# A change to a kernel

A Trainium2 kernel in Tile for eight cores. Each change is traced through the code before it is run; then its result is given, and at the end why.

## The inputs

From the reference program:

~~~python
kernel_name = 'mk_xattn_seq_d2_seqx_r8_6285d1'
~~~

The reference program's inputs, by name, type and shape, before any split over the cores:

~~~text
x: bfloat16 [4, 256, 512]
ctx_4096: bfloat16 [4, 1601, 512]
fside_BxSxS_0: bfloat16 [4, 256, 256]
~~~

## The kernel

This version passes the check below.

~~~python
from concourse import bass, mybir
from concourse.masks import make_identity
F32 = mybir.dt.float32
BF16 = mybir.dt.bfloat16
ACT = mybir.ActivationFunctionType
OP = mybir.AluOpType
BIG = -1.0e30
def input_shard_spec():
    b = (("core_a", "core_b"), None, None)
    return {"x": b, "ctx_4096": b}
def kernel(tc, ins, outs):
    nc = tc.nc
    x, ctx, w = ins["x"], ins["ctx_4096"], ins["fside_BxSxS_0"]
    out = outs[0]
    with (
        tc.sbuf_pool(name="const", bufs=1) as const,
        tc.sbuf_pool(name="work", bufs=2) as work,
    ):
        ident_f = const.tile([128, 128], F32, name="ident_f")
        ident = const.tile([128, 128], BF16, name="ident")
        neg_half = const.tile([128, 128], F32, name="neg_half")
        make_identity(nc, ident_f[:])
        nc.vector.tensor_copy(ident[:], ident_f[:])
        nc.vector.memset(neg_half[:], -0.5)
        c_sb = const.tile([128, 12, 512], BF16, name="c_sb")
        c_tail = const.tile([128, 512], BF16, name="c_tail")
        x_sb = const.tile([128, 2, 512], BF16, name="x_sb")
        w_sb = const.tile([128, 4, 2, 256], BF16, name="w_sb")
        main = ctx[0, 0:1536, :].rearrange("(p k) m -> p k m", k=12)
        nc.sync.dma_start(out=c_tail[0:65, :], in_=ctx[0, 1536:1601, :])
        for j in range(4):
            eng = nc.scalar if j % 2 else nc.sync
            eng.dma_start(out=c_sb[:, 3 * j : 3 * j + 3, :], in_=main[:, 3 * j : 3 * j + 3, :])
        nc.sync.dma_start(out=x_sb[:], in_=x[0].rearrange("(c p) n -> p c n", p=128))
        nc.scalar.dma_start(out=w_sb[:], in_=w.rearrange("b (o p) i -> p b o i", p=128))
        wt = const.tile([128, 4, 2, 256], BF16, name="wt")
        at = const.tile([128, 4, 512], BF16, name="at")
        p_sb = [const.tile([128, 512], BF16, name=f"p{c}") for c in range(2)]
        ks = [(c_sb[:, k, :], 128) for k in range(12)] + [(c_tail[0:65, :], 65)]
        with (
            tc.psum_pool(name="pg", bufs=1) as pg,
            tc.psum_pool(name="pt", bufs=2) as pt,
        ):
            d_sb = const.tile([128, 512], F32, name="d_sb")
            gs = []
            for t in range(4):
                g = pg.tile([128, 512], F32, name=f"g{t}")
                gs.append(g)
                for k, (c, n) in enumerate(ks):
                    nc.tensor.matmul(
                        g[:], c[:, t * 128 : (t + 1) * 128], c, start=(k == 0), stop=(k == 12)
                    )
                nc.vector.tensor_tensor(
                    d_sb[:, t * 128 : (t + 1) * 128], g[:, t * 128 : (t + 1) * 128], ident_f[:], op=OP.mult
                )
            for b in range(4):
                for i in range(2):
                    tp = pt.tile([128, 256], BF16, name="tp")
                    for o in range(2):
                        nc.tensor.transpose(
                            tp[:, o * 128 : (o + 1) * 128], w_sb[:, b, o, i * 128 : (i + 1) * 128], ident[:]
                        )
                    nc.scalar.copy(wt[:, b, i, :], tp[:])
            for t in range(4):
                g = gs[t]
                nc.tensor.matmul(g[:], neg_half[:], d_sb[:], start=False, stop=True, skip_group_check=True)
                m8 = work.tile([128, 8], F32, name="m8")
                r = work.tile([128, 512], BF16, name="r")
                nc.vector.max(out=m8[:], in_=g[:])
                nc.vector.match_replace(out=r[:], in_to_replace=m8[:], in_values=g[:], imm_value=BIG)
                tp = pt.tile([128, 512], BF16, name="tp2")
                for j in range(4):
                    nc.tensor.transpose(
                        tp[:, j * 128 : (j + 1) * 128], r[:, j * 128 : (j + 1) * 128], ident[:]
                    )
                for j in range(4):
                    dst, src = at[:, j, t * 128 : (t + 1) * 128], tp[:, j * 128 : (j + 1) * 128]
                    if j == t:
                        nc.vector.scalar_tensor_tensor(
                            out=dst, in0=src, scalar=BIG / 10, in1=ident[:], op0=OP.is_le, op1=OP.add
                        )
                    else:
                        nc.vector.tensor_scalar(out=dst, in0=src, scalar1=BIG / 10, scalar2=None, op0=OP.is_le)
        mine = const.tile([128, 2, 512], BF16, name="mine")
        every = const.tile([128, 8, 1024], BF16, name="every")
        with tc.psum_pool(name="pp", bufs=1) as pp, tc.psum_pool(name="pz", bufs=1) as pz:
            pts = [[pp.tile([128, 256], F32, name=f"pt{o}{h}") for h in range(2)] for o in range(2)]
            for o in range(2):
                for h in range(2):
                    nc.tensor.matmul(
                        pts[o][h][:], ident[:], x_sb[:, o, h * 256 : (h + 1) * 256], start=True, stop=True
                    )
            for blk in range(8):
                b = blk % 4
                for h in range(2):
                    for o in range(2):
                        xb = work.tile([128, 256], BF16, name="xb")
                        nc.scalar.copy(xb[:], pts[o][h][:])
                        nc.vector.scalar_tensor_tensor(
                            out=p_sb[o][:, h * 256 : (h + 1) * 256], in0=xb[:], scalar=0.01, in1=xb[:],
                            op0=OP.mult, op1=OP.max,
                        )
                zt = work.tile([128, 4, 256], BF16, name="zt")
                for j in range(4):
                    z = pz.tile([128, 256], F32, name=f"z{j}")
                    for i in range(2):
                        nc.tensor.matmul(
                            z[:], p_sb[i][:, j * 128 : (j + 1) * 128], wt[:, b, i, :], start=(i == 0), stop=(i == 1)
                        )
                    nc.vector.tensor_scalar(out=zt[:, j, :], in0=z[:], scalar1=1.0 / 9.0, scalar2=None, op0=OP.mult)
                for h in range(2):
                    for o in range(2):
                        for j in range(4):
                            nc.tensor.matmul(
                                pts[o][h][:],
                                zt[:, j, o * 128 : (o + 1) * 128],
                                at[:, j, h * 256 : (h + 1) * 256],
                                start=False,
                                stop=(j == 3),
                                skip_group_check=True,
                            )
            for o in range(2):
                for h in range(2):
                    nc.vector.tensor_copy(mine[:, o, h * 256 : (h + 1) * 256], pts[o][h][:])
        with tc.collective(replica_groups=[list(range(8))], shared_outs=[every[:]], sems=1) as cc:
            (recv,) = cc.sems
            cc.remote_dma_broadcast_einops(
                every[:], mine[:].rearrange("p o n -> p (o n)"), remote_sem=recv, repeat="R p f -> S p R f"
            )
            cc.wait_inc(recv, 16, acquire=[every[:]])
        for b in range(4):
            nc.sync.dma_start(
                out=out[b].rearrange("(o p) n -> p o n", p=128),
                in_=every[:, 2 * b, :].rearrange("p (o n) -> p o n", o=2),
            )
~~~

## The check

Each version is built for the chip and then run in the instruction-level simulator with its race detector on. The run must end, and the outputs must be finite and agree with the reference within bounds. A version can fail by a data race, a semaphore race, a deadlock, NaN or inf, wrong values, a read of memory that it has not written, or a refusal by the build. The simulator fills memory that was never written with NaN and refuses most reads of bytes that still belong to an earlier tile. Tile gives a tile its slot at its first write; tiles of one tag take their slots in the order in which the code first writes them, while other ready work may be reordered; a deadlock over slots is found when the kernel is built.

## Change 1, to the kernel above

~~~diff
--- before.py
+++ after.py
@@ -1,13 +1,33 @@
+from contextlib import ExitStack
 from concourse import bass, mybir
+from concourse.libnrt import get_dma_mask_from_physical, PhysicalAddress, logical_to_physical_core_id
 from concourse.masks import make_identity
 F32 = mybir.dt.float32
 BF16 = mybir.dt.bfloat16
 ACT = mybir.ActivationFunctionType
 OP = mybir.AluOpType
+POOL = mybir.EngineType.Pool
 BIG = -1.0e30
+NODE = 128
 def input_shard_spec():
     b = (("core_a", "core_b"), None, None)
     return {"x": b, "ctx_4096": b}
+def _target(arm, rank):
+    lg = arm.logical
+    dst = lg - lg % 8 + rank
+    phys = logical_to_physical_core_id(dst % NODE, arm.node_id_4 & 1, trn_type="TRN2")
+    pa = PhysicalAddress.from_phys(phys)
+    assert phys // 8 == arm.pa.phys // 8
+    return pa, get_dma_mask_from_physical(arm.pa.phys, phys)
+def _mask_from(arm, src, dst):
+    lg = arm.logical - arm.logical % 8
+    phys = [
+        logical_to_physical_core_id((lg + r) % NODE, arm.node_id_4 & 1, trn_type="TRN2") for r in (src, dst)
+    ]
+    return get_dma_mask_from_physical(*phys)
+def _arms(tc):
+    for arm in tc.SwitchCoreId([POOL], n=2 * NODE):
+        yield arm, arm.logical % 8
 def kernel(tc, ins, outs):
     nc = tc.nc
     x, ctx, w = ins["x"], ins["ctx_4096"], ins["fside_BxSxS_0"]
@@ -15,121 +35,153 @@
     with (
         tc.sbuf_pool(name="const", bufs=1) as const,
         tc.sbuf_pool(name="work", bufs=2) as work,
+        tc.psum_pool(name="ps", bufs=1) as ps,
+        ExitStack() as stack,
     ):
+        c_sb = const.tile([128, 12, 512], BF16, name="c_sb")
+        c_tail = const.tile([128, 512], BF16, name="c_tail")
+        x_sb = const.tile([128, 2, 512], BF16, name="x_sb")
+        w_sb = const.tile([128, 4, 2, 256], BF16, name="w_sb")
+        at_own = [const.tile([128, 4, 128], BF16, name=f"at_own{t}") for t in range(2)]
+        at_peer = [const.tile([128, 4, 128], BF16, name=f"at_peer{t}") for t in range(2)]
+        mine = const.tile([128, 2, 256], BF16, name="mine")
+        gat = [const.tile([128, 2, 2, 256], BF16, name=f"gat{b}") for b in range(4)]
+        main = ctx[0, 0:1536, :].rearrange("(p k) m -> p k m", k=12)
+        for j in range(4):
+            eng = nc.scalar if j % 2 else nc.sync
+            eng.dma_start(out=c_sb[:, 3 * j : 3 * j + 3, :], in_=main[:, 3 * j : 3 * j + 3, :])
+        nc.sync.dma_start(out=c_tail[0:65, :], in_=ctx[0, 1536:1601, :])
+        h_sp = nc.sync.partition_id() % 2
+        xr = x[0].rearrange("(c p) n -> p c n", p=128)
+        nc.sync.dma_start(out=x_sb[:, :, 0:256], in_=xr[:, :, bass.ds(h_sp * 256, 256)])
+        nc.sync.dma_start(out=x_sb[:, :, 256:512], in_=xr[:, :, bass.ds(256 - h_sp * 256, 256)])
+        nc.scalar.dma_start(out=w_sb[:], in_=w.rearrange("b (o p) i -> p b o i", p=128))
+        h_pe = nc.tensor.partition_id() % 2
         ident_f = const.tile([128, 128], F32, name="ident_f")
         ident = const.tile([128, 128], BF16, name="ident")
         neg_half = const.tile([128, 128], F32, name="neg_half")
         make_identity(nc, ident_f[:])
         nc.vector.tensor_copy(ident[:], ident_f[:])
         nc.vector.memset(neg_half[:], -0.5)
-        c_sb = const.tile([128, 12, 512], BF16, name="c_sb")
-        c_tail = const.tile([128, 512], BF16, name="c_tail")
-        x_sb = const.tile([128, 2, 512], BF16, name="x_sb")
-        w_sb = const.tile([128, 4, 2, 256], BF16, name="w_sb")
-        main = ctx[0, 0:1536, :].rearrange("(p k) m -> p k m", k=12)
-        nc.sync.dma_start(out=c_tail[0:65, :], in_=ctx[0, 1536:1601, :])
+        cc = stack.enter_context(
+            tc.collective(
+                replica_groups=[list(range(8))],
+                shared_outs=[t[:] for t in at_peer] + [t[:] for t in gat],
+                sems=6,
+            )
+        )
+        a_sems, f_sems = cc.sems[0:2], cc.sems[2:6]
+        banks = [f"bank{i}" for i in range(8)]
+        def psum(i, shape, dt=F32):
+            return ps.tile(shape, dt, name=f"ps{i}", tag=banks[i])
+        ks = [(c_sb[:, k, :], 128) for k in range(12)] + [(c_tail[0:65, :], 65)]
+        g = [psum(t, [128, 512]) for t in range(2)]
+        for k, (c, _) in enumerate(ks):
+            for t in range(2):
+                nc.tensor.matmul(
+                    g[t][:], c[:, bass.ds(h_pe * 256 + t * 128, 128)], c, start=(k == 0), stop=(k == 12)
+                )
+        sq = const.tile([128, 12, 512], F32, name="sq")
+        sqt = const.tile([128, 512], F32, name="sqt")
+        nc.gpsimd.memset(sqt[:], 0.0)
         for j in range(4):
-            eng = nc.scalar if j % 2 else nc.sync
-            eng.dma_start(out=c_sb[:, 3 * j : 3 * j + 3, :], in_=main[:, 3 * j : 3 * j + 3, :])
-        nc.sync.dma_start(out=x_sb[:], in_=x[0].rearrange("(c p) n -> p c n", p=128))
-        nc.scalar.dma_start(out=w_sb[:], in_=w.rearrange("b (o p) i -> p b o i", p=128))
+            nc.scalar.square(sq[:, 3 * j : 3 * j + 3, :], c_sb[:, 3 * j : 3 * j + 3, :])
+        nc.scalar.square(sqt[0:65, :], c_tail[0:65, :])
+        acc = sq[:, 0, :]
+        for k in (1, 3, 4, 6, 7, 9, 10):
+            nc.vector.tensor_tensor(sq[:, 0, :], acc, sq[:, k, :], op=OP.add)
+        for k in (5, 8, 11):
+            nc.gpsimd.tensor_tensor(sq[:, 2, :], sq[:, 2, :], sq[:, k, :], op=OP.add)
+        nc.vector.tensor_tensor(sq[:, 0, :], acc, sqt[:], op=OP.add)
+        nc.vector.tensor_tensor(sq[:, 0, :], acc, sq[:, 2, :], op=OP.add)
+        rp = psum(2, [128, 512])
+        nc.tensor.matmul(rp[:], neg_half[:], acc, start=True, stop=True)
+        r_sb = const.tile([128, 512], F32, name="r_sb")
+        nc.scalar.copy(r_sb[:], rp[:])
         wt = const.tile([128, 4, 2, 256], BF16, name="wt")
-        at = const.tile([128, 4, 512], BF16, name="at")
-        p_sb = [const.tile([128, 512], BF16, name=f"p{c}") for c in range(2)]
-        ks = [(c_sb[:, k, :], 128) for k in range(12)] + [(c_tail[0:65, :], 65)]
-        with (
-            tc.psum_pool(name="pg", bufs=1) as pg,
-            tc.psum_pool(name="pt", bufs=2) as pt,
-        ):
-            d_sb = const.tile([128, 512], F32, name="d_sb")
-            gs = []
+        for b in range(4):
+            tp = psum(3 + b % 2, [128, 2, 256], BF16)
+            for i in range(2):
+                for o in range(2):
+                    nc.tensor.transpose(
+                        tp[:, i, o * 128 : (o + 1) * 128], w_sb[:, b, o, i * 128 : (i + 1) * 128], ident[:]
+                    )
+            nc.scalar.copy(wt[:, b, :, :], tp[:])
+        for t in range(2):
+            s_sb = work.tile([128, 512], F32, name="s_sb")
+            m8 = work.tile([128, 8], F32, name="m8")
+            r = work.tile([128, 512], BF16, name="r")
+            nc.vector.tensor_tensor(s_sb[:], g[t][:], r_sb[:], op=OP.add)
+            nc.vector.max(out=m8[:], in_=s_sb[:])
+            nc.vector.match_replace(out=r[:], in_to_replace=m8[:], in_values=s_sb[:], imm_value=BIG)
+            tp = psum(t, [128, 4, 128], BF16)
+            for j in range(4):
+                off = (h_pe * 256 + j * 128) if j < 2 else (256 - h_pe * 256 + (j - 2) * 128)
+                nc.tensor.transpose(tp[:, j, :], r[:, bass.ds(off, 128)], ident[:])
+            nc.vector.tensor_scalar(out=at_own[t][:], in0=tp[:], scalar1=BIG / 10, scalar2=None, op0=OP.is_le)
+            nc.vector.tensor_tensor(at_own[t][:, t, :], at_own[t][:, t, :], ident[:], op=OP.add)
+            for arm, rank in _arms(tc):
+                pa, mask = _target(arm, rank ^ 1)
+                cc.remote_dma(
+                    at_peer[t][:], at_own[t][:], remote_sem=a_sems[t], pid=pa.pnc, routing_id=pa.rid,
+                    dma_engine_mask=mask,
+                )
+            cc.wait_inc(a_sems[t], 16, acquire=[at_peer[t][:]])
+        p_sb = const.tile([128, 2, 512], BF16, name="p_sb")
+        pts = [None] * 4
+        def rhs(t, j):
+            return at_own[t][:, j, :] if t < 2 else at_peer[t - 2][:, (j + 2) % 4, :]
+        for blk in range(8):
+            b = blk % 4
+            zt = work.tile([128, 4, 256], BF16, name="zt")
             for t in range(4):
-                g = pg.tile([128, 512], F32, name=f"g{t}")
-                gs.append(g)
-                for k, (c, n) in enumerate(ks):
-                    nc.tensor.matmul(
-                        g[:], c[:, t * 128 : (t + 1) * 128], c, start=(k == 0), stop=(k == 12)
-                    )
-                nc.vector.tensor_tensor(
-                    d_sb[:, t * 128 : (t + 1) * 128], g[:, t * 128 : (t + 1) * 128], ident_f[:], op=OP.mult
+                cols = slice(t * 128, (t + 1) * 128)
+                if blk == 0:
+                    xb = x_sb[:, :, cols]
+                else:
+                    xt = work.tile([128, 2, 128], BF16, name="xb")
+                    nc.scalar.copy(xt[:], pts[t][:])
+                    xb = xt[:]
+                nc.vector.scalar_tensor_tensor(
+                    out=p_sb[:, :, cols], in0=xb, scalar=0.01, in1=xb, op0=OP.mult, op1=OP.max
                 )
-            for b in range(4):
+                z = psum(4 + t, [128, 256])
                 for i in range(2):
-                    tp = pt.tile([128, 256], BF16, name="tp")
+                    nc.tensor.matmul(z[:], p_sb[:, i, cols], wt[:, b, i, :], start=(i == 0), stop=(i == 1))
+                nc.scalar.mul(zt[:, t, :], z[:], 1.0 / 9.0)
+            if blk == 0:
+                for t in range(4):
+                    pts[t] = psum(t, [128, 2, 128])
                     for o in range(2):
-                        nc.tensor.transpose(
-                            tp[:, o * 128 : (o + 1) * 128], w_sb[:, b, o, i * 128 : (i + 1) * 128], ident[:]
+                        nc.tensor.matmul(
+                            pts[t][:, o, :], ident[:], x_sb[:, o, t * 128 : (t + 1) * 128],
+                            start=(o == 0), stop=True, skip_group_check=True,
                         )
-                    nc.scalar.copy(wt[:, b, i, :], tp[:])
-            for t in range(4):
-                g = gs[t]
-                nc.tensor.matmul(g[:], neg_half[:], d_sb[:], start=False, stop=True, skip_group_check=True)
-                m8 = work.tile([128, 8], F32, name="m8")
-                r = work.tile([128, 512], BF16, name="r")
-                nc.vector.max(out=m8[:], in_=g[:])
-                nc.vector.match_replace(out=r[:], in_to_replace=m8[:], in_values=g[:], imm_value=BIG)
-                tp = pt.tile([128, 512], BF16, name="tp2")
-                for j in range(4):
-                    nc.tensor.transpose(
-                        tp[:, j * 128 : (j + 1) * 128], r[:, j * 128 : (j + 1) * 128], ident[:]
-                    )
-                for j in range(4):
-                    dst, src = at[:, j, t * 128 : (t + 1) * 128], tp[:, j * 128 : (j + 1) * 128]
-                    if j == t:
-                        nc.vector.scalar_tensor_tensor(
-                            out=dst, in0=src, scalar=BIG / 10, in1=ident[:], op0=OP.is_le, op1=OP.add
+            for t in range(4 if blk < 7 else 2):
+                for o in range(2):
+                    for j in range(4):
+                        nc.tensor.matmul(
+                            pts[t][:, o, :], zt[:, j, o * 128 : (o + 1) * 128], rhs(t, j),
+                            start=False, stop=(j == 3), skip_group_check=True,
                         )
-                    else:
-                        nc.vector.tensor_scalar(out=dst, in0=src, scalar1=BIG / 10, scalar2=None, op0=OP.is_le)
-        mine = const.tile([128, 2, 512], BF16, name="mine")
-        every = const.tile([128, 8, 1024], BF16, name="every")
-        with tc.psum_pool(name="pp", bufs=1) as pp, tc.psum_pool(name="pz", bufs=1) as pz:
-            pts = [[pp.tile([128, 256], F32, name=f"pt{o}{h}") for h in range(2)] for o in range(2)]
-            for o in range(2):
-                for h in range(2):
-                    nc.tensor.matmul(
-                        pts[o][h][:], ident[:], x_sb[:, o, h * 256 : (h + 1) * 256], start=True, stop=True
-                    )
-            for blk in range(8):
-                b = blk % 4
-                for h in range(2):
-                    for o in range(2):
-                        xb = work.tile([128, 256], BF16, name="xb")
-                        nc.scalar.copy(xb[:], pts[o][h][:])
-                        nc.vector.scalar_tensor_tensor(
-                            out=p_sb[o][:, h * 256 : (h + 1) * 256], in0=xb[:], scalar=0.01, in1=xb[:],
-                            op0=OP.mult, op1=OP.max,
-                        )
-                zt = work.tile([128, 4, 256], BF16, name="zt")
-                for j in range(4):
-                    z = pz.tile([128, 256], F32, name=f"z{j}")
-                    for i in range(2):
-                        nc.tensor.matmul(
-                            z[:], p_sb[i][:, j * 128 : (j + 1) * 128], wt[:, b, i, :], start=(i == 0), stop=(i == 1)
-                        )
-                    nc.vector.tensor_scalar(out=zt[:, j, :], in0=z[:], scalar1=1.0 / 9.0, scalar2=None, op0=OP.mult)
-                for h in range(2):
-                    for o in range(2):
-                        for j in range(4):
-                            nc.tensor.matmul(
-                                pts[o][h][:],
-                                zt[:, j, o * 128 : (o + 1) * 128],
-                                at[:, j, h * 256 : (h + 1) * 256],
-                                start=False,
-                                stop=(j == 3),
-                                skip_group_check=True,
-                            )
-            for o in range(2):
-                for h in range(2):
-                    nc.vector.tensor_copy(mine[:, o, h * 256 : (h + 1) * 256], pts[o][h][:])
-        with tc.collective(replica_groups=[list(range(8))], shared_outs=[every[:]], sems=1) as cc:
-            (recv,) = cc.sems
-            cc.remote_dma_broadcast_einops(
-                every[:], mine[:].rearrange("p o n -> p (o n)"), remote_sem=recv, repeat="R p f -> S p R f"
-            )
-            cc.wait_inc(recv, 16, acquire=[every[:]])
+        nc.scalar.copy(mine[:, :, 0:128], pts[0][:])
+        nc.vector.tensor_copy(mine[:, :, 128:256], pts[1][:])
+        for arm, rank in _arms(tc):
+            if rank == 0:
+                for b in range(4):
+                    inc = sum(_mask_from(arm, s, 0).bit_count() for s in (2 * b, 2 * b + 1) if s)
+                    cc.wait_inc(f_sems[b], inc, acquire=[gat[b][:]])
+            else:
+                pa, mask = _target(arm, 0)
+                cc.remote_dma(
+                    gat[rank // 2][:, rank % 2], mine[:], remote_sem=f_sems[rank // 2], pid=pa.pnc,
+                    routing_id=pa.rid, dma_engine_mask=mask,
+                )
         for b in range(4):
-            nc.sync.dma_start(
-                out=out[b].rearrange("(o p) n -> p o n", p=128),
-                in_=every[:, 2 * b, :].rearrange("p (o n) -> p o n", o=2),
-            )
+            dst = out[b].rearrange("(o p) (h n) -> p h o n", p=128, h=2)
+            if b == 0:
+                nc.sync.dma_start(out=dst[:, 0], in_=mine[:])
+                nc.scalar.dma_start(out=dst[:, 1], in_=gat[0][:, 1])
+            else:
+                for hh in range(2):
+                    (nc.sync if hh else nc.scalar).dma_start(out=dst[:, hh], in_=gat[b][:, hh])
~~~

### Trace

1. The diff, in order.
- Helpers: `_target` and `_mask_from` turn ranks into physical ids and engine masks; `_arms` switches on core id on Pool only.
- Tiles: one PSUM pool `ps` with tags `bank0..bank7`; new `at_own`, `at_peer`, `mine` [128,2,256] and `gat`.
- Loads: `x_sb` arrives in two halves, own half first, by `h_sp`.
- Collective opened early, with six semaphores.
- Gram: two row tiles per core, chosen by `h_pe`; norms come from `sq`, `sqt` and `rp` into `r_sb`.
- Transposes of w go through banks 3 and 4; selection covers two tiles, then a peer exchange.
- Block loop: `pts[t]` in banks 0 to 3, `z` in banks 4 to 7.
- Ending: gather to rank 0, then output from `mine` and `gat`.

2. Do the norms cover every row? ACT squares k=0..11 and rows 0:65 of the tail. DVE adds k=1,3,4,6,7,9,10 into slot 0, and Pool adds 5,8,11 into slot 2. Then `sqt` and slot 2 join: 0,1,3,4,6,7,9,10 with 2,5,8,11 is all twelve. Partitions 65..127 of `sqt` are zero from `nc.gpsimd.memset(sqt[:], 0.0)`. The `neg_half` matmul gives -0.5 times the column sum on every partition, which is what `d_sb` gave before. The sum is complete.

3. Local column order. For h=1, row tile t=0 is 256:384. Offsets for j=0..3 are 256, 384, 0, 128; for h=0 they are 0, 128, 256, 384. So j=0,1 is the own half and the diagonal block is j==t, where `ident` is added. `x_sb` uses the same order: h=1 loads 256:512 first and 0:256 second. All offsets stay within 512.

4. Peer order. A peer's tile has its own half at j'=0,1 and this core's half at 2,3. `at_peer[t - 2][:, (j + 2) % 4, :]` maps j=0 to 2, j=1 to 3, j=2 to 0 and j=3 to 1. Contraction block j of `zt` therefore meets the matching token block. The permutation is right.

5. PSUM space and order. Each tag holds at most [128,512] F32, 2 KiB, one bank; eight tags fill eight banks exactly. Bank 0: `g[0]`, `tp` of t=0, `pts[0]`. Bank 1 is alike. Bank 2: `rp`, `pts[2]`. Bank 3: w transposes b=0,2, then `pts[3]`. Bank 4: b=1,3, then `z` of t=0 in each block. Each successor's first write follows, in code, the predecessor's last reader: the `s_sb` add for `g`, `at_own` for `tp`, ACT copies for `rp` and w. No predecessor has a later reader that needs its successor, so no slot cycle appears.

6. Does `start=(o == 0)` spoil the second half of `pts[t]`? o=0 clears the whole bank and writes columns 0:128. o=1 finds its bits clear and overwrites 128:256, the first idiom of the Trainium skill's "PSUM — Partial Sum Buffer". The reverse issue would let o=0 clear o=1's bits. Both matmuls write the same bank of one tile, `pts[t]`, so Tile keeps them in code order. Later matmuls, all `start=False`, add. The seed needs x unactivated, and `x_sb` supplies it.

7. Block loop. blk=0, t=0: `p_sb` comes from `x_sb`, z goes to bank 4, and ACT scales it into `zt`. blk=1 copies `pts[t]` after block 0's o and j matmuls; PE's next write to `pts[t]` follows that read. Mid trip blk=4 uses b=0 weights again. At blk=7 only t=0,1 accumulate, the own 256 tokens, and only those feed `mine`. All four `zt` slices are still made, so the contraction is whole.

8. Operand legality. The add `s_sb` has one PSUM input; `max` and `match_replace` now read SBUF. Pool touches only SBUF. BF16 transposes write even unit-step runs of 128. The register-held stationary offset starts are multiples of 128 elements, within each row. In-place `at_own[t][:, t, :]` reads and writes one quadrant start.

9. Exchange semaphores. Each core sends tile 0 with `remote_sem=a_sems[0]`, then waits 16, then tile 1 with `a_sems[1]`. Both sides send before waiting, so no cycle forms. Each semaphore has one sender and one wait. Is 16 right when the final waits count `bit_count()`? The target here is `rank ^ 1`, whose core shares an SEngine, and 16 holds if that mask is full. The mask function's body is not printed. Were it smaller, the wait would never be met.

10. Gather semaphores. Rank 3 writes `gat[1][:, 1]` and raises `f_sems[1]`; rank 2 writes `gat[1][:, 0]`. Rank 0 waits for the sum of both popcounts, so it passes only after both land. For b=0, `if s` drops source 0, leaving rank 1 alone, and `gat[0][:, 0]` is never read on rank 0. The last, b=3, sums ranks 6 and 7. No partial count can stand for both.

11. Buffer lifetime. `at_own`, `mine`, `at_peer` and `gat` are const tiles, never rewritten after sending. Remote writes are declared in `shared_outs` at entry, before any send. The stack closes before the pools, since it was entered last.

12. Output. Rank 0 writes h=0 from core 2b and h=1 from core 2b+1; `(h n)` with n=256 puts them at 0:256 and 256:512. On ranks 1 to 7, though, the same DMAs read `gat`, which nobody writes there. Formerly every core held all of `every`. If every core's output or DMA read is examined, the unwritten bytes are met there. The printed lines do not say whose output is compared; full `out[b]` for all four batches is complete on rank 0, and the deliberate rank-0 gather fits a check of that core alone.

13. Weighing. Layout, norms, bits, banks and arithmetic close. Two places stay open: unwritten `gat` on ranks 1 to 7, and the constant 16. The riskiest new access is the rank-0 read of `gat[b][:, hh]`, closed by `cc.wait_inc(f_sems[b], inc, acquire=[gat[b][:]])`. The forecast is a pass, with NaN on other ranks or a hang on 16 as the alternatives.

Verdict before the run: it passes the check (chance of passing: 72 in 100).

### Result

The version read memory that it had not written, or went out of bounds.

~~~text
concourse.bass_interp.WorkerFailure: Worker process crashed during simulation: 2 (exit code 1), 3 (exit code 1), 4 (exit code 1), 5 (exit code 1), 6 (exit code 1), 7 (exit code 1), 8 (exit code 1)
Worker 2 raised RuntimeError: Attempt to read data for sbuf tensor gat0_112 (id: 15) accessed memory that's uninitialized
(The other workers' errors are in this exception's `raised`, and on stderr.)
~~~

## Trying a fix

Step 12 found this: seven workers, 2 to 8, crash, likely ranks 1 to 7, and worker 2 names `gat0_112`, the first of four `gat` tiles read without a writer. A repair must deliver all eight `mine` halves on every core that outputs them; zeros would only hide it.

~~~diff
--- before.py
+++ after.py
@@ -20,10 +20,4 @@
     assert phys // 8 == arm.pa.phys // 8
     return pa, get_dma_mask_from_physical(arm.pa.phys, phys)
-def _mask_from(arm, src, dst):
-    lg = arm.logical - arm.logical % 8
-    phys = [
-        logical_to_physical_core_id((lg + r) % NODE, arm.node_id_4 & 1, trn_type="TRN2") for r in (src, dst)
-    ]
-    return get_dma_mask_from_physical(*phys)
 def _arms(tc):
     for arm in tc.SwitchCoreId([POOL], n=2 * NODE):
@@ -46,5 +40,5 @@
         at_peer = [const.tile([128, 4, 128], BF16, name=f"at_peer{t}") for t in range(2)]
         mine = const.tile([128, 2, 256], BF16, name="mine")
-        gat = [const.tile([128, 2, 2, 256], BF16, name=f"gat{b}") for b in range(4)]
+        gat = const.tile([128, 8, 512], BF16, name="gat")
         main = ctx[0, 0:1536, :].rearrange("(p k) m -> p k m", k=12)
         for j in range(4):
@@ -67,9 +61,9 @@
             tc.collective(
                 replica_groups=[list(range(8))],
-                shared_outs=[t[:] for t in at_peer] + [t[:] for t in gat],
-                sems=6,
+                shared_outs=[t[:] for t in at_peer] + [gat[:]],
+                sems=3,
             )
         )
-        a_sems, f_sems = cc.sems[0:2], cc.sems[2:6]
+        a_sems, recv = cc.sems[0:2], cc.sems[2]
         banks = [f"bank{i}" for i in range(8)]
         def psum(i, shape, dt=F32):
@@ -167,21 +161,12 @@
         nc.scalar.copy(mine[:, :, 0:128], pts[0][:])
         nc.vector.tensor_copy(mine[:, :, 128:256], pts[1][:])
-        for arm, rank in _arms(tc):
-            if rank == 0:
-                for b in range(4):
-                    inc = sum(_mask_from(arm, s, 0).bit_count() for s in (2 * b, 2 * b + 1) if s)
-                    cc.wait_inc(f_sems[b], inc, acquire=[gat[b][:]])
-            else:
-                pa, mask = _target(arm, 0)
-                cc.remote_dma(
-                    gat[rank // 2][:, rank % 2], mine[:], remote_sem=f_sems[rank // 2], pid=pa.pnc,
-                    routing_id=pa.rid, dma_engine_mask=mask,
-                )
+        cc.remote_dma_broadcast_einops(
+            gat[:], mine[:].rearrange("p o n -> p (o n)"), remote_sem=recv, repeat="R p f -> S p R f"
+        )
+        cc.wait_inc(recv, 16, acquire=[gat[:]])
         for b in range(4):
             dst = out[b].rearrange("(o p) (h n) -> p h o n", p=128, h=2)
-            if b == 0:
-                nc.sync.dma_start(out=dst[:, 0], in_=mine[:])
-                nc.scalar.dma_start(out=dst[:, 1], in_=gat[0][:, 1])
-            else:
-                for hh in range(2):
-                    (nc.sync if hh else nc.scalar).dma_start(out=dst[:, hh], in_=gat[b][:, hh])
+            for hh in range(2):
+                (nc.sync if hh else nc.scalar).dma_start(
+                    out=dst[:, hh], in_=gat[:, 2 * b + hh, :].rearrange("p (o n) -> p o n", o=2)
+                )
~~~

Eight pushes of 2 give `recv` its 16 on every core, and `acquire=[gat[:]]` holds all output reads until then. Each sender fills one slice of 512, so ranks 2b and 2b+1 supply both halves of batch b. The tile takes 8 KiB per partition, as the four old ones did together. The new risk is one collective holding both masked peer sends and a broadcast; the constant 16 on `a_sems` also remains unproved. Both look smaller than the fault removed. Chance of passing: 77 in 100.

The patched version passed the check.

The run confirms, in the simulator and not on a chip, that one broadcast into `gat` removes the unwritten reads and that a broadcast can share the collective with the peer sends. The patch cures the fault but gives up the gather to rank 0 with its four separate waits: all output reads now await `recv`. Issuing the output DMAs only on rank 0 would also remove the unwritten reads, but it could pass only if rank 0's output alone is compared, and the run does not show which cores' outputs are compared.

## Why change 1 failed

The deciding rule is the check's own: a DMA's read of SBUF memory that the version has not written fails on whichever core it occurs. Before the change the broadcast filled `every` on all eight cores, and `cc.wait_inc(recv, 16, acquire=[every[:]])` ordered the output after it, so unguarded output DMAs were sound. On a chip (not run) the seven cores would store stale SBUF bytes into their own `out`; rank 0's result would be unaffected.

The trace in hindsight. Step 12 found the place and let it go: it turned the matter into whose output is compared. That was irrelevant, since the stated check fails such an unwritten read by an output DMA on any core. The unguarded `for b in range(4):` and `_target(arm, 0)` were enough to settle it. Step 13 then named the read on rank 0 as the riskiest, closed by a wait that only one arm announces. On ranks 1 to 7 the join only pads the count up to rank 0's, with no data behind it, so the reads after the join go ahead and meet unwritten bytes.

Step 9 is also loose. Here `cc.wait_inc` only declares a count and holds no engine: it is this core's later reads and writes of `at_peer[t]` that wait for the count. Its doubt about 16 does not hold for the pair exchange as simulated: the patched version keeps that line and passed. Step 4's permutation stands with the patched version too. Step 10's counts were not tested by it, since the patch removes those waits.

To carry over. When a broadcast to all cores becomes a gather to one rank, check on each core that every byte of the gathered tile it reads is written there, or keep the read under the receiving rank's arm; a DMA's read of unwritten SBUF on any core fails the check, whatever output is compared.
